# A change to a kernel

A Trainium2 kernel in raw Bass. Each change is traced through the code before it is run; then its result is given, and at the end why.

## The inputs

From the reference program:

~~~python
kernel_name = 'mk_early_fusion_d1_tok_img768_r4_4321bd'
~~~

The reference program's inputs, by name, type and shape:

~~~text
x: float32 [4, 3, 64, 64]
txt: float32 [4, 128, 192]
L0_tok_conv_w: float32 [192, 3, 4, 4]
L0_tok_conv_b: float32 [192]
L0_tok_k_w: float32 [96, 192]
L0_tok_k_b: float32 [96]
L0_tok_v_w: float32 [96, 192]
L0_tok_v_b: float32 [96]
L0_tok_q_w: float32 [96, 192]
L0_tok_q_b: float32 [96]
L0_tok_proj_w: float32 [192, 96]
L0_tok_proj_b: float32 [192]
L0_attn_Wqkv: float32 [192, 576]
L0_attn_bqkv: float32 [576]
L0_attn_Wb1: float32 [192, 128]
L0_attn_Wb2: float32 [128, 60]
L0_attn_temperature: float32 [1]
L0_attn_Wproj: float32 [192, 192]
L0_attn_bproj: float32 [192]
L0_attn_ln_w: float32 [192]
L0_attn_ln_b: float32 [192]
L0_attn_mn_w: float32 [16]
L0_attn_mn_b: float32 [16]
L0_ffn_router_w: float32 [8, 192]
L0_ffn_w1: float32 [8, 512, 192]
L0_ffn_w2: float32 [8, 192, 512]
~~~

## The kernel

This version passes the check below. Parts that the changes do not touch are left out, as marked.

~~~python
from contextlib import ExitStack
from math import log, prod
import concourse.bass as bass
from concourse import mybir
ALU = mybir.AluOpType
ACT = mybir.ActivationFunctionType
F32 = mybir.dt.float32
F16 = mybir.dt.float16
BF16 = mybir.dt.bfloat16
I32 = mybir.dt.int32
U32 = mybir.dt.uint32
AX_X = mybir.AxisListType.X
P = 128
B = 4
NI = 256
D = 192
DC = D // 2
KD = 96
NP1 = 3 * 4 * 4 + 1
CT = 3
T = B * CT
IT = NI // P
H = 12
DH = D // H
SLOT = 4 * DH
HG = P // SLOT
G = H // HG
GB = G // 2
VS = 64.0
FS = 4.0
HIDDEN = -1e30
VE = DH + 1
R = 128
E = 8
FI = 512
MC = FI // P
NS = T * 2 + E - 1
NSP = NS + 1
LEAD = 7
STEP = 8
LAG = 2
assert (NS - LEAD) % STEP == 0
WIN = STEP + LAG
WINDOWS = [0] + list(range(LEAD - LAG, NS - LAG, STEP))
assert WIN * 3 < 32 and LEAD <= WIN
NTOK = T * P
WS = 256.0
RS = 64.0
WHOLE = 1.5 * 2.0 ** 23
HALF = 0.5 - 0.5 / P
# ... lines 51 to 54 left out
XW = W2L + MC * D
STG = 2048
EPS = 1e-5
PI = 3.141592653589793
RSQRT_MAGIC = float(0x5F3759DF)
NO_TOKEN = 100000.0
def build(nc, A, x2_dram, y_dram, out):
    with ExitStack() as ctx:
        def sb(name, shape, dt=F32):
            return ctx.enter_context(nc.sbuf_tensor(name, shape, dt))
        def sem(name):
            return ctx.enter_context(nc.semaphore(name))
        bank = [ctx.enter_context(nc.psum_tensor(f"bank{i}", [P, 512], F32)) for i in range(8)]
# ... lines 68 to 98 left out
        ident = sb("ident", [P, P])
        ident16 = sb("ident16", [P, P], F16)
        ident_b = sb("ident_b", [P, P], BF16)
        hidden = sb("hidden", [P, P], BF16)
        before = sb("before", [P, P])
# ... lines 104 to 126 left out
        h, raw = hr[:, :, 0:D], hr[:, :, D:D + E]
        w_half = sb("w_half", [P, 2, 2, 3 * D + R + E], F16)
        lnw = sb("lnw", [P, 2])
        lnb = sb("lnb", [P, 2])
# ... lines 131 to 179 left out
        def carve(words):
            at[0] += words
            return late[:, at[0] - words:at[0]]
# ... lines 183 to 260 left out
        s_pr_mm = sem("pr_mm")
        s_pr_ready = sem("pr_ready")
        s_ga_ready = sem("ga_ready")
        s_dph_ready = sem("dph_ready")
# ... lines 265 to 277 left out
        s_state_mm = sem("state_mm")
        s_state32 = sem("state32")
        s_sthigh_ready = sem("sthigh_ready")
        s_state_ready = sem("state_ready")
        s_stnum_mm = sem("stnum_mm")
        s_num_mm = sem("num_mm")
        s_o_ready = sem("o_ready")
        s_var_ready = sem("var_ready")
        s_ohat_ready = sem("ohat_ready")
        s_rstd_ready = sem("rstd_ready")
        s_x2_ready = sem("x2_ready")
        s_last_oT_mm = sem("last_oT_mm")
        s_last_oT = sem("last_oT")
        s_last_proj = sem("last_proj")
        s_pair_proj = sem("pair_proj")
        s_r2_ready = sem("r2_ready")
        s_xhi_ready = sem("xhi_ready")
        s_xlo_ready = sem("xlo_ready")
        s_x2_stored = [sem(f"x2_stored{i}") for i in range(2)]
        s_w_loaded = [sem(f"w_loaded{i}") for i in range(2 * T // CT)]
        s_w_high = sem("w_high")
        s_w_low = sem("w_low")
        s_iota_ready = sem("iota_ready")
        s_ls_ready = sem("ls_ready")
        s_ex_ready = sem("ex_ready")
        s_pb_ready = sem("pb_ready")
        s_sel_ready = sem("sel_ready")
        s_sums_ready = sem("sums_ready")
        s_rank_mm = sem("rank_mm")
        s_imp_mm = sem("imp_mm")
        s_slot_ready = sem("slot_ready")
        s_onehot_ready = sem("onehot_ready")
        s_cole_ready = sem("cole_ready")
        s_colb_ready = sem("colb_ready")
        s_imp_ready = sem("imp_ready")
        s_src_mm = sem("src_mm")
        s_rows_ready = sem("rows_ready")
        s_expert_ready = sem("expert_ready")
        s_xg_clear = sem("xg_clear")
        s_gathered = [sem(f"gathered{i}") for i in range(4)]
        s_scattered = [sem(f"scattered{i}") for i in range(4)]
        s_xe_mm = sem("xe_mm")
        s_xe_ready = sem("xe_ready")
        s_up_mm = sem("up_mm")
        s_act_ready = sem("act_ready")
        s_high_ready = sem("high_ready")
        s_low_ready = sem("low_ready")
        s_actT_mm = sem("actT_mm")
        s_actT_high = sem("actT_high")
        s_actT_low = sem("actT_low")
        s_down_mm = sem("down_mm")
        s_y_ready = sem("y_ready")
        s_y_loaded = [[sem(f"y{k}_loaded{b}") for b in range(B)] for k in range(2)]
        s_gate_ready = sem("gate_ready")
        s_first_scaled = sem("first_scaled")
        s_sum_ready = sem("sum_ready")
        s_out_done = sem("out_done")
        PT = T - CT
        rows_at = {8: 0}
        st_count = lambda t: t // CT * 2 + t % CT
        def turns(lag, n):
            order = [("tr", 0), ("tr", 1)]
            for t in range(T + 2):
                order += [("tr", t + 2)] * (t + 2 < T) + [("o", t - lag)] * (0 <= t - lag < n)
            return {k: n for n, k in enumerate(order)}
        use0, use1 = turns(4, PT), turns(5, PT - 2)
        parts = {"w1a": (FI, P, W1H, W1L), "w1b": (FI, P, W1BH, W1BL), "w2": (MC * D, P, W2H, W2L)}
        jobs = [(k, e0) for k in parts for e0 in range(0, E, STG // parts[k][0])]
        FIRST = 4
        staging = [late[:, n * STG:(n + 1) * STG] if n < FIRST else early[:, n % 2 * STG:(n % 2 + 1) * STG] for n in range(len(jobs))]
        high_at = {0: 4, 3: 5, 5: 6, 8: 7}
        low_at = {2: 4, 5: 5, 7: 6}
        def staged(n, half=None):
            kind, e0 = jobs[n]
            width, _rows, high, low = parts[kind]
            ne = STG // width
            es = slice(0, ne) if half is None else slice(half * ne // 2, (half + 1) * ne // 2)
            wx_ = by_expert[:, e0 + es.start:e0 + es.stop, :]
            return (staging[n][:, 0:ne * width].rearrange("p (e c) -> p e c", c=width)[:, es, :],
                    wx_[:, :, high:high + width], wx_[:, :, low:low + width])
        def twice(t, n):
            return eb[:, t % 2, n * D:(n + 1) * D].rearrange("p (h e) -> p h e", e=DH).unsqueeze(2).broadcast_to([P, H, 2, DH])
        def half_of(t, n, low):
            heads = qk[:, t, n * H:(n + 1) * H]
            if n == 0:
                return heads[:, :, 2 * low:2 * low + 2, :]
            return heads.rearrange("p h (a b) e -> p h a b e", b=2)[:, :, :, low, :]
        num = bank[6][:, 0:H * VE].rearrange("p (h e) -> p h e", e=VE)
        yt = [v[:, 0:T * D].rearrange("p (t d) -> p t d", t=T) for v in (v32[:].rearrange("p t e -> p (t e)"), late)]
        block = ctx.enter_context(nc.Block())
        @block.sync
        def _(sp):
            for dst, src in ((cwb, A["cwb"]), (wtok, A["wtok"]), (btok, A["btok"]), (unit, A["unit"]), (pjt, A["pjt"]), (pjb, A["pjb"])):
                sp.dma_start(dst[:], src).then_inc(s_tok_loaded, 16)
            sp.dma_start(xp1, A["xp1"]).then_inc(s_img_loaded, 16)
            def weights(n):
                kind, e0 = jobs[n]
                width = parts[kind][0]
                cols = STG // width * width
                w = A[kind][:, e0 * width:e0 * width + cols]
                if kind == "w1b":
                    for r in range(2):
                        sp.dma_start(staging[n][r * 64:(r + 1) * 64, 0:cols], w).then_inc(s_w_loaded[n], 16)
                else:
                    sp.dma_start(staging[n][:, 0:cols], w).then_inc(s_w_loaded[n], 16)
            weights(0)
            for b in range(B):
                sp.dma_start(h[:, CT * b + IT, :], A["txt"][b]).then_inc(s_txt_loaded, 16)
            for dst, src_ in ((wq[:, :, 0:3 * D + R], A["wq"]), (lnw[:], A["lnw"]), (lnb[:], A["lnb"]), (bq, A["bqkv"]),
                             (wb2[:], A["wb2"]), (wp[0:DC, :, 0:D], A["wp"]), (mnw[:], A["mnw"]), (mnb[:], A["mnb"]),
                             (bp[DC:DC + 1, :], A["bproj"]), (temp[:], A["temp"]), (wr[:], A["wr"])):
                sp.dma_start(dst, src_).then_inc(s_attn_loaded, 16)
            for n in range(1, FIRST):
# ... lines 391 to 393 left out
            for v in range(2):
                sp.dma_start(w_half[D - P + v:D - P + v + 1, 1, 1, 0:3 * D], bias_half[:, v, :]).then_inc(s_bias_placed, 16)
            sp.wait_ge(s_himg_mm, B)
            for n in range(FIRST, len(jobs)):
# ... lines 398 to 416 left out
        def _(pool):
            step = [0]
            def link(ins):
                step[0] += 1
                ins.then_inc(s_pool_step, 1)
                pool.wait_ge(s_pool_step, step[0])
            pool.memset(ident[:], 0.0).then_inc(s_pool_step, 1)
            pool.memset(ident16[:], 0.0).then_inc(s_pool_step, 1)
            pool.memset(ident_b[:], 0.0).then_inc(s_pool_step, 1)
            pool.memset(hidden[:], HIDDEN).then_inc(s_pool_step, 1)
# ... lines 427 to 430 left out
            pool.wait_ge(s_pool_step, 7)
            for m in (ident, ident16, ident_b):
                pool.affine_select(out=m[:], in_=m[:], compare_op=ALU.not_equal, fill=1.0, base=0,
                                   pattern=[[-1, P]], channel_multiplier=1).then_inc(s_const_ready, 1)
# ... lines 435 to 446 left out
            pool.tensor_tensor(bias_half[:, 1, :], bq, bias_half[:, 0, :], ALU.subtract).then_inc(s_biaslow_ready, 1)
            pool.tensor_tensor(w_half[:, 1, 0, :], wq[:, 0, :], w_half[:, 0, 0, :], ALU.subtract).then_inc(s_wqlow_ready, 1)
            pool.tensor_tensor(w_half[0:D - P, 1, 1, :], wq[0:D - P, 1, :], w_half[0:D - P, 0, 1, :], ALU.subtract).then_inc(s_wqlow_ready, 1)
            def x_low(t):
                pool.wait_ge(s_xhigh_ready, 2 * (t + 1))
                pool.tensor_tensor(xs[:, t % 2, P:2 * P], xn[:, t % 2, 0:P], xs[:, t % 2, 0:P], ALU.subtract).then_inc(s_xlow_ready, 1)
                pool.tensor_tensor(xs[:, t % 2, P + D:2 * D], xn[:, t % 2, P:D], xs[:, t % 2, 2 * P:P + D], ALU.subtract).then_inc(s_xlow_ready, 1)
# ... lines 454 to 462 left out
            def gated_values(b):
                w = slice(b * CT * H, (b + 1) * CT * H)
                g_ = gate1[:].rearrange("p t h -> p (t h)")[:, w]
                pool.tensor_tensor(v32[:, w, :], v32[:, w, :], g_.unsqueeze(2).broadcast_to([P, CT * H, DH]), ALU.mult).then_inc(s_gated, 1)
            def values_low(b):
                w = slice(b * CT * H, (b + 1) * CT * H)
                pool.wait_ge(s_vhigh_ready, b + 1)
                pool.tensor_tensor(vg[:, w, 1, 0:DH], v32[:, w, :], vg[:, w, 0, 0:DH], ALU.subtract).then_inc(s_vg_ready, 1)
            def rows_low(b):
                pool.wait_ge(s_xhi_ready, 2 * (b + 1))
                xrow, xf = xr[:, b % 2 * CT:(b % 2 + 1) * CT, :], x2[:, b % 2, :, :]
                pool.tensor_tensor(xrow[:, :, P:2 * P], xf[:, :, 0:P], xrow[:, :, 0:P], ALU.subtract).then_inc(s_xlo_ready, 1)
                pool.tensor_tensor(xrow[:, :, P + D:2 * D], xf[:, :, P:D], xrow[:, :, 2 * P:P + D], ALU.subtract).then_inc(s_xlo_ready, 1)
            def state_low(t):
                pool.wait_ge(s_sthigh_ready, st_count(t) + 1)
                pool.tensor_tensor(st_half[:, t % 2, 1, :], state[:], st_half[:, t % 2, 0, :], ALU.subtract).then_inc(s_state_ready, 1)
            def normed_heads(b):
                pool.wait_ge(s_rstd_ready, b + 1)
                pool.tensor_tensor(o[:, b % 2], o[:, b % 2], nwt[:, 1, :].unsqueeze(2).broadcast_to([P, CT * H, DH]), ALU.mult).then_inc(s_ohat_ready, 1)
# ... lines 482 to 500 left out
            def gather(i):
                if i >= 4:
                    pool.wait_ge(s_xe_mm, i - 3)
                pool.indirect_dma_start(xg[:, i % 4, :], None, x2_dram, bass.IndirectOffsetOnAxis(ap=tok_row[:, i:i + 1], axis=0),
                                        bounds_check=NTOK - 1, oob_is_err=False).then_inc(s_gathered[i % 4], 16)
            def scatter(i):
                if i == 0:
                    pool.wait_ge(s_rows_ready, 2)
                pool.wait_ge(s_y_ready, i + 1)
                pool.indirect_dma_start(y_dram, bass.IndirectOffsetOnAxis(ap=dst_row[:, i:i + 1], axis=0), ye[:, i % 4, :], None,
                                        bounds_check=2 * NTOK - 1, oob_is_err=False).then_inc(s_scattered[i % 4], 16)
# ... lines 512 to 524 left out
        def _(pe):
# ... lines 526 to 543 left out
            def scores(b):
                pe.wait_ge(s_g_ready, b // 2 + 1)
                if b >= 2:
                    pe.wait_ge(s_prob_ready, IT * (b - 1))
                else:
                    pe.wait_ge(s_axt_ready, 1)
                    pe.wait_ge(s_mt_ready, 1)
                for n in range(IT):
                    q0 = b * NI + n * P
                    mm = pe.matmul(bank[b % 2][:, n * NI:(n + 1) * NI], xp1[:, q0:q0 + P], gsb[:, b * NI:(b + 1) * NI], start=True, stop=True)
                mm.then_inc(s_score_mm, 1)
            def values(i):
                pe.wait_ge(s_wv_ready, 1)
                if i >= 2:
                    pe.wait_ge(s_vp_ready, i - 1)
                for n in range(IT):
                    m0 = (i * IT + n) * P
                    mm = pe.matmul(bank[5 + i % 2][:, n * D:(n + 1) * D], xp1[:, m0:m0 + P], wv, start=True, stop=True)
                mm.then_inc(s_vp_mm, 1)
            def prob_t(b):
                pe.wait_ge(s_prob_ready, IT * (b + 1))
                if b == 0:
                    pe.wait_ge(s_const_ready, 6)
                    pe.wait_ge(s_wv_ready, 1)
                if b >= 2:
                    pe.wait_ge(s_pT_ready, b - 1)
                for n in range(IT):
                    for j in range(IT):
                        mm = pe.transpose(bank[2 + b % 2][:, j * NI + n * P:j * NI + (n + 1) * P], prob[:, b % 2, n, j * P:(j + 1) * P], ident[:])
                mm.then_inc(s_pT_mm, 1)
            def himg(b):
                pe.wait_ge(s_pT_ready, b + 1)
                if b == 0:
                    pe.wait_ge(s_vp_ready, B)
                if b >= 2:
                    pe.wait_ge(s_himg_ready, IT * (b - 1))
                for n in range(IT):
                    for j in range(IT):
                        mm = pe.matmul(bank[5 + b % 2][:, n * D:(n + 1) * D], probT[:, b % 2, j, n * P:(n + 1) * P], vs[:, b * IT + j, :],
                                       start=(j == 0), stop=(j == IT - 1))
                mm.then_inc(s_himg_mm, 1)
# ... lines 585 to 625 left out
            def x_t(t):
                pe.wait_ge(s_xlow_ready, 2 * (t + 1))
                if t >= 2:
                    pe.wait_ge(s_xT_ready, t - 1)
                else:
                    pe.wait_ge(s_prob_ready, B * IT)
                ps = bank[t % 2][:, 0:3 * P // 2].bitcast(F16)
                for j in range(3):
                    mm = pe.transpose(ps[:, j * P:(j + 1) * P], xs[:, t % 2, j * P:(j + 1) * P], ident16[:])
                mm.then_inc(s_xT_mm, 1)
            def projected(out_, t, c0, c1):
                x_, w = xT[:, t % 2], w_half[:, :, :, c0:c1]
                pe.matmul(out_, x_[:, 0], w[:, 0, 0], start=True, stop=False)
                pe.matmul(out_, x_[:, 1], w[:, 0, 0], start=False, stop=False)
                pe.matmul(out_, x_[:, 0], w[:, 1, 0], start=False, stop=False)
                pe.matmul(out_, x_[:, 2], w[:, 0, 1], start=False, stop=False)
                return pe.matmul(out_, x_[0:D - P + 2, 3], w[0:D - P + 2, 1, 1], start=False, stop=True)
            def queries_keys(t):
                pe.wait_ge(s_xT_ready, t + 1)
                if t == 0:
                    pe.wait_ge(s_wqlow_ready, 2)
                    pe.wait_ge(s_bias_placed, 32)
                    pe.wait_ge(s_ones_ready, 4)
                    pe.wait_ge(s_pT_ready, B)
                    pe.wait_ge(s_himg_ready, B * IT)
                if t >= 2:
                    pe.wait_ge(s_f32_ready, t - 1)
                projected(bank[2 + t % 2][:, 0:2 * D], t, 0, 2 * D).then_inc(s_qk_mm, 1)
            def values_hidden(t):
                if t >= 2:
                    pe.wait_ge(s_v_ready, t - 1)
                    pe.wait_ge(s_g1_ready, t - 1)
                projected(bank[4 + t % 2][:, 0:D + R + E], t, 2 * D, 3 * D + R + E).then_inc(s_vb_mm, 1)
            def hidden_t(t):
                pe.wait_ge(s_g1_ready, t + 1)
                if t >= 1:
                    pe.wait_ge(s_gT_ready, t)
                pe.transpose(bank[6][:, 0:P], g1[:, t % 2, :], ident[:]).then_inc(s_gT_mm, 1)
            def params(t):
                pe.wait_ge(s_gT_ready, t + 1)
                if t >= 1:
                    pe.wait_ge(s_pr_ready, t)
                else:
                    pe.wait_ge(s_wpr_ready, 2)
                pe.matmul(bank[7][:, 0:4 * H], g1T[:, t % 2, :], wb2[:], start=True, stop=True).then_inc(s_pr_mm, 1)
            def heads_t(t):
                if t == 0:
                    pe.wait_ge(s_xT_ready, T)
                pe.wait_ge(s_qlow_ready, t + 1)
                pe.wait_ge(s_klow_ready, t + 1)
                for half, u, full, free in ((0, use0["tr", t], s_t0_full, s_t0_free), (1, use1["tr", t], s_t1_full, s_t1_free)):
                    if u:
                        pe.wait_ge(free, u)
                    for g in range(G):
                        h0 = half * H + g * HG
                        mm = pe.transpose(bank[half][:, 0:G * P // 2].bitcast(F16)[:, g * P:(g + 1) * P], qk[:, t, h0:h0 + HG].rearrange("p h s e -> p (h s e)"), ident16[:])
                    mm.then_inc(full, 1)
            x_t(0)
            for t in range(T + 2):
                if t == T:
                    heads_t(0)
                if t < T:
                    queries_keys(t)
                    if t + 1 < T:
                        x_t(t + 1)
                    values_hidden(t)
                if 1 <= t <= T:
                    hidden_t(t - 1)
                if t >= 2:
                    params(t - 2)
            def masked_scores(t, half):
                if t:
                    pe.wait_ge(s_atlow_ready, 4 * (t - 1) + 2 * half + 2)
                elif half == 0:
                    pe.wait_ge(s_f32_ready, T)
                    pe.wait_ge(s_g1_ready, T)
                    pe.wait_ge(s_v_ready, T)
                for i in range(HG):
                    pe.matmul(bank[2 + 2 * half + i][:, 0:GB * P].rearrange("p (g l) -> p g l", g=GB), ident_b[:], hidden[:].unsqueeze(1).broadcast_to([P, GB, P]),
                              start=True, stop=False, skip_group_check=True)
                if half == 0:
                    pe.wait_ge(s_t0_free, use0["tr", t] + 1)
                    pe.wait_ge(s_t1_free, use1["tr", t] + 1)
                for g in range(half * GB, (half + 1) * GB):
                    for i in range(HG):
                        r = slice(SLOT * i, SLOT * (i + 1))
                        mm = pe.matmul(bank[2 + 2 * half + i][:, g % GB * P:(g % GB + 1) * P], kT[r, t % 2, g * P:(g + 1) * P], qT[r, t % 2, g * P:(g + 1) * P],
                                       start=False, stop=True, tile_position=(SLOT * i, 0), skip_group_check=True)
                mm.then_inc(s_at_mm, 1)
            def state_step(t):
                b, c = divmod(t, CT)
                pe.wait_ge(s_vg_ready, b + 1)
                if t == 0:
                    pe.wait_ge(s_pr_ready, T)
                else:
                    pe.wait_ge(s_state32, b * 2 + c)
                for g in range(G):
                    for v in range(2):
                        mm = pe.matmul(bank[7][:, g * HG * VE:(g + 1) * HG * VE],
                                       qk[:, t, H + g * HG:H + (g + 1) * HG].rearrange("p h s e -> p (h s e)"),
                                       vg[:, t * H + g * HG:t * H + (g + 1) * HG, v, :],
                                       start=(c == 0 and g == 0 and v == 0), stop=(c == 1 and g == G - 1 and v == 1), skip_group_check=True)
                mm.then_inc(s_state_mm, 1)
            def state_numerators(t):
                b, c = divmod(t, CT)
                if t == 0:
                    pe.wait_ge(s_gT_ready, T)
                else:
                    pe.wait_ge(s_o_ready, t)
                if c:
                    pe.wait_ge(s_state_ready, 2 * b + c)
                    for g in range(G):
                        w = slice(g * HG * VE, (g + 1) * HG * VE)
                        for v in range(2):
                            mm = pe.matmul(num[:, g * HG:(g + 1) * HG, :], qT[:, t % 2, g * P:(g + 1) * P], st_half[:, (t - 1) % 2, v, w],
                                           start=(g == 0 and v == 0), stop=False, skip_group_check=True)
                    mm.then_inc(s_stnum_mm, 1)
            def numerators(t, half):
                c = t % CT
                for n in (2 * half, 2 * half + 1):
                    i, g0 = n % 2, n // 2 * GB
                    pe.wait_ge(s_atlow_ready, 4 * t + n + 1)
                    for g in range(g0, g0 + GB):
                        hh = g * HG + i
                        for a_, v in ((0, 0), (0, 1), (1, 0)):
                            mm = pe.matmul(num[:, hh, :], at_half[:, a_, i, g, :], vg[:, t * H + hh, v, :],
                                           start=(c == 0 and n == 0 and g == 0 and a_ == 0 and v == 0), stop=(n == 3 and g == G - 1 and a_ == 1), skip_group_check=True)
                    mm.then_inc(s_num_mm, 1)
            def outputs_t(t):
                b, c = divmod(t, CT)
                pe.wait_ge(s_t0_free, use0["o", t])
                pe.wait_ge(s_ohat_ready, b + 1)
                for j in range(2):
                    mm = pe.transpose(bank[0][0:DC, j * P:(j + 1) * P],
                                      o[:, b % 2, c * H:(c + 1) * H, :].rearrange("p h e -> p (h e)")[:, j * DC:(j + 1) * DC], ident[:])
                mm.then_inc(s_t0_full, 1)
            def project(t):
                pe.wait_ge(s_t0_free, use0["o", t] + 1)
                pe.wait_ge(s_t1_free, use1["o", t])
                if t == 0:
                    pe.wait_ge(s_wpr_ready, 2)
                for j in range(2):
                    mm = pe.matmul(bank[1][:, 0:D + E], oT[0:DC + j, t % 2, j, :], wp[0:DC + j, j, :], start=(j == 0), stop=(j == 1))
                mm.then_inc(s_t1_full, 1)
            masked_scores(0, 0)
            masked_scores(0, 1)
            heads_t(1)
            state_step(0)
            state_numerators(0)
            for t in range(T + 1):
                if t < T:
                    numerators(t, 0)
                if t + 1 < T:
                    masked_scores(t + 1, 0)
                if t + 2 < T:
                    heads_t(t + 2)
                if t < T:
                    numerators(t, 1)
                if t + 1 < T:
                    masked_scores(t + 1, 1)
                if 0 <= t - 4 < PT:
                    outputs_t(t - 4)
                if 0 <= t - 5 < PT - 2:
                    project(t - 5)
                if t + 1 < T:
                    if (t + 1) % CT < 2:
                        state_step(t + 1)
                    state_numerators(t + 1)
            def last_outputs_t(i):
                mm = None
                for j in range(2):
                    c0 = i % 2 * 2 * P + j * P
                    mm = pe.transpose(bank[2 + i // 2][0:DC, c0:c0 + P],
                                      o[:, (B - 1) % 2, i * H:(i + 1) * H, :].rearrange("p h e -> p (h e)")[:, j * DC:(j + 1) * DC], ident[:])
                return mm
            def project_to(place, rows):
                mm = None
                for j in range(2):
                    mm = pe.matmul(place, rows[0:DC + j, j, :], wp[0:DC + j, j, :], start=(j == 0), stop=(j == 1))
                return mm
            def column(bk, n):
                return bank[bk][:, n * (D + E):(n + 1) * (D + E)]
            pe.wait_ge(s_atlow_ready, 4 * T)
            pe.wait_ge(s_t0_free, use0["o", PT - 1] + 1)
            project_to(column(5, 0), oT[:, (PT - 2) % 2])
            project_to(column(5, 1), oT[:, (PT - 1) % 2]).then_inc(s_pair_proj, 1)
            pe.wait_ge(s_ohat_ready, B)
            last_outputs_t(0)
            last_outputs_t(1).then_inc(s_last_oT_mm, 1)
            pe.wait_ge(s_last_oT, 1)
            project_to(column(4, 0), oT[:, 0])
            project_to(column(4, 1), oT[:, 1]).then_inc(s_last_proj, 1)
            pe.wait_ge(s_ohat_ready, B + 1)
            last_outputs_t(2).then_inc(s_last_oT_mm, 1)
            pe.wait_ge(s_last_oT, 2)
            pe.wait_ge(s_t1_free, len(use1))
            project_to(column(1, 0), oT[:, 2]).then_inc(s_last_proj, 1)
            def keep_busy(n):
                for _ in range(n):
                    pe.matmul(bank[6][:, 256:512], ident16[:], w_half[:, 0, 0, 0:256], start=False, stop=False, skip_group_check=True)
            keep_busy(40)
            pe.wait_ge(s_sel_ready, 1)
            pe.wait_ge(s_ones_ready, 1)
            ranks = bank[0][:, 0:T * E]
            pe.matmul(ranks, before[:], selsum.rearrange("p e t -> p (e t)"), start=True, stop=False)
            pe.wait_ge(s_sums_ready, 1)
            pe.matmul(bank[3][:, 0:E], ones[:], inc[:, :, T - 1], start=True, stop=True)
            pe.matmul(ranks, ones[:], inc.rearrange("p e t -> p (e t)"), start=False, stop=True).then_inc(s_rank_mm, 1)
            keep_busy(50)
            pe.wait_ge(s_colb_ready, 1)
            for n in range(2 * T):
                if n % E == 0:
                    pe.wait_ge(s_onehot_ready, n // E + 1)
                mm = pe.matmul(bank[2][:, 0:NSP], cola[:, n, :], colb[:, n, :], start=(n == 0), stop=(n == 2 * T - 1))
            mm.then_inc(s_src_mm, 1)
            pe.wait_ge(s_pb_ready, 1)
            pe.matmul(bank[5][:, 0:T * E], ones[:], pb.rearrange("p t e -> p (t e)"), start=True, stop=True).then_inc(s_imp_mm, 1)
            def rows_t(i, k, rnd, first=False):
                pe.wait_ge(s_gathered[k], 16 * (rnd + 1))
                if not first:
                    pe.wait_ge(s_xe_ready, i - 1)
                ps = bank[k % 2][:, 0:3 * P // 2].bitcast(F16)
                for j in range(3):
                    mm = pe.transpose(ps[:, j * P:(j + 1) * P], xg[:, k, j * P:(j + 1) * P], ident16[:])
                mm.then_inc(s_xe_mm, 1)
            def weights(n, count=WIN):
                word = pe.value_load(expert[0:1, bass.ds(n, 1)], min_val=0, max_val=8 ** WIN - 1)
                return [wx[:, bass.ds(pe.snap(((word >> 3 * k) & 7) * XW), XW)] for k in range(count)]
            def up(i, k, w, first=False):
                pe.wait_ge(s_xe_ready, i + 1)
                if not first:
                    pe.wait_ge(s_high_ready, i - 1)
                k %= 2
                o_ = bank[2 + k][:, :]
                pe.matmul(o_, xe[:, k, 0:P], w[:, W1H:W1H + FI], start=True, stop=False)
                pe.matmul(o_, xe[:, k, P:2 * P], w[:, W1H:W1H + FI], start=False, stop=False)
                pe.matmul(o_, xe[:, k, 0:P], w[:, W1L:W1L + FI], start=False, stop=False)
                pe.matmul(o_, xe[:, k, 2 * P:3 * P], w[:, W1BH:W1BH + FI], start=False, stop=False)
                pe.matmul(o_, xe[:, k, 2 * P:3 * P], w[:, W1BL:W1BL + FI], start=False, stop=True).then_inc(s_up_mm, 1)
            def act_t(i, k, first=False):
                pe.wait_ge(s_low_ready, i + 1)
                if not first:
                    pe.wait_ge(s_actT_high, i)
                    pe.wait_ge(s_actT_low, i)
                k %= 2
                for v, half in enumerate((acth, actl)):
                    ps = bank[6 + v][:, 0:FI // 2].bitcast(F16)
                    for m in range(MC):
                        mm = pe.transpose(ps[:, m * P:(m + 1) * P], half[:, k, m * P:(m + 1) * P], ident16[:])
                mm.then_inc(s_actT_mm, 1)
            def down(i, k, w, first=False):
                pe.wait_ge(s_actT_high, i + 1)
                pe.wait_ge(s_actT_low, i + 1)
# ... lines 879 to 917 left out
        def _(act):
            def weights_high(n):
                w, high, _low = staged(n)
                act.wait_ge(s_w_loaded[n], 16 * (2 if jobs[n][0] == "w1b" else 1))
                act.activation(high, w, ACT.Copy, scale=WS).then_inc(s_w_high, 1)
# ... lines 923 to 937 left out
            def softmax(b):
                act.wait_ge(s_nbias_ready, b + 1)
                if b >= 2:
                    act.wait_ge(s_pT_mm, b - 1)
                for n in range(IT):
                    i = b * IT + n
                    act.activation(prob[:, b % 2, n, :], bank[b % 2][:, n * NI:(n + 1) * NI], ACT.Exp, bias=nbias[:, i:i + 1],
                                   scale=KD ** -0.5, accum_out=rsum[:, i:i + 1]).then_inc(s_prob_ready, 1)
            def himg(b):
                act.wait_ge(s_himg_mm, b + 1)
                act.wait_ge(s_rinv_ready, b + 1)
                for n in range(IT):
                    i = b * IT + n
                    act.activation(h[:, b * CT + n, :], bank[5 + b % 2][:, n * D:(n + 1) * D], ACT.Copy, scale=rinv[:, i:i + 1]).then_inc(s_himg_ready, 1)
# ... lines 952 to 954 left out
            for b in range(B):
# ... lines 956 to 958 left out
                if b == 1:
                    act.wait_ge(s_wq_ready, 5)
                    act.activation(w_half[:, 0, :, :], wq, ACT.Copy).then_inc(s_wqhigh_ready, 1)
                    act.wait_ge(s_bq_ready, 1)
                    act.activation(bias_half[:, 0, :], bq, ACT.Copy).then_inc(s_wqhigh_ready, 1)
# ... lines 964 to 970 left out
            def x_high(t):
                act.wait_ge(s_xn_ready, t + 1)
                if t >= 2:
                    act.wait_ge(s_xT_mm, t - 1)
                act.activation(xs[:, t % 2, 0:P], xn[:, t % 2, 0:P], ACT.Copy).then_inc(s_xhigh_ready, 1)
                act.activation(xs[:, t % 2, 2 * P:P + D], xn[:, t % 2, P:D], ACT.Copy).then_inc(s_xhigh_ready, 1)
            x_high(0)
            x_high(1)
            for t in range(T + 2):
# ... lines 980 to 998 left out
                if t >= 2:
                    act.wait_ge(s_pr_mm, t - 1)
                    act.activation(pr[:, t - 2, :], bank[7][:, 0:4 * H], ACT.Copy, scale=sh[:, t - 2:t - 1]).then_inc(s_pr_ready, 1)
                if t < T:
                    act.wait_ge(s_f32_ready, t + 1)
# ... lines 1004 to 1007 left out
            def heads_t(t):
                if t >= 2:
                    act.wait_ge(s_at_mm, 2 * (t - 1))
                    if (t - 2) % CT:
                        act.wait_ge(s_stnum_mm, st_count(t - 2))
                act.wait_ge(s_t0_full, use0["tr", t] + 1)
                act.activation(qT[:, t % 2, :], bank[0][:, 0:G * P // 2].bitcast(F16), ACT.Copy).then_inc(s_t0_free, 1)
                act.wait_ge(s_t1_full, use1["tr", t] + 1)
                act.activation(kT[:, t % 2, :], bank[1][:, 0:G * P // 2].bitcast(F16), ACT.Copy).then_inc(s_t1_free, 1)
            act.wait_ge(s_pr_ready, T)
            act.activation(ga[:], pr[:, :, 0:2 * H], ACT.Tanh, scale=0.5).then_inc(s_ga_ready, 1)
            act.activation(gb[:], pr[:, :, 2 * H:4 * H], ACT.Tanh).then_inc(s_ga_ready, 1)
            act.wait_ge(s_dph_ready, 1)
            act.activation(gd[:], gc[:], ACT.Sin, scale=PI / 4).then_inc(s_sin_ready, 1)
            def scores_high(t, n):
                i, g0 = n % 2, n // 2 * GB
                act.wait_ge(s_at_mm, 2 * t + n // 2 + 1)
                act.activation(at_half[:, 0, i, g0:g0 + GB, :], bank[2 + n][:, 0:GB * P].rearrange("p (g l) -> p g l", g=GB), ACT.Relu).then_inc(s_athigh_ready, 1)
# ... lines 1026 to 1032 left out
            def values_high(b):
                act.wait_ge(s_gated, b + 1)
                act.activation(vg[:, b * CT * H:(b + 1) * CT * H, 0, 0:DH], v32[:, b * CT * H:(b + 1) * CT * H, :], ACT.Copy).then_inc(s_vhigh_ready, 1)
            def rows_high(b):
                act.wait_ge(s_r2_ready, (1, 2, 2, 3)[b])
                if b >= 2:
                    act.wait_ge(s_xlo_ready, 2 * (b - 1))
                for t in range(b * CT, (b + 1) * CT):
                    act.activation(x2[:, b % 2, t % CT, :], h[:, t, :], ACT.Identity, bias=nwt[:, 4, t:t + 1], scale=r2[:, t:t + 1]).then_inc(s_x2_ready, 1)
                act.wait_ge(s_x2_ready, (b + 1) * CT)
                if b >= 2:
                    act.wait_ge(s_x2_stored[b % 2], 16)
                xrow, xf = xr[:, b % 2 * CT:(b % 2 + 1) * CT, :], x2[:, b % 2, :, :]
                act.activation(xrow[:, :, 0:P], xf[:, :, 0:P], ACT.Copy).then_inc(s_xhi_ready, 1)
                act.activation(xrow[:, :, 2 * P:P + D], xf[:, :, P:D], ACT.Copy).then_inc(s_xhi_ready, 1)
            def head_outputs(t):
                b, c = divmod(t, CT)
                act.wait_ge(s_num_mm, 4 * (t + 1))
                if t >= 2:
                    act.wait_ge(s_var_ready, t - 1)
                act.activation(osq[:, t % 2], num[:, :, 0:DH], ACT.Square)
                act.activation(o[:, b % 2, c * H:(c + 1) * H, :], num[:, :, 0:DH], ACT.Copy)
                act.activation(den_sq[:, b % 2, c * H:(c + 1) * H], num[:, :, DH], ACT.Square, bias=den_eps[:, 0:1], scale=EPS ** 0.5).then_inc(s_o_ready, 1)
            def state_high(t):
                act.wait_ge(s_state32, st_count(t) + 1)
                act.activation(st_half[:, t % 2, 0, :], state[:], ACT.Copy).then_inc(s_sthigh_ready, 1)
            values_high(0)
            heads_t(1)
            state_high(0)
            for t in range(T + 1):
# ... lines 1063 to 1069 left out
                if t + 1 < T:
                    scores_high(t + 1, 2)
                    scores_high(t + 1, 3)
                if 0 <= t - 4 < PT:
                    act.wait_ge(s_t0_full, use0["o", t - 4] + 1)
                    act.activation(oT[0:DC, (t - 4) % 2, :, :].rearrange("p c n -> p (c n)"), bank[0][0:DC, 0:2 * P], ACT.Copy).then_inc(s_t0_free, 1)
# ... lines 1076 to 1091 left out
            act.wait_ge(s_rank_mm, 1)
            act.activation(xg.rearrange("p k (a n) -> p (k a) n", n=P), ident16[:].unsqueeze(1).broadcast_to([P, 4 * 2 * D // P, P]), ACT.Copy, scale=0.0).then_inc(s_xg_clear, 1)
            def silu(i, k, first=False):
                act.wait_ge(s_up_mm, i + 1)
                if not first:
                    act.wait_ge(s_low_ready, i - 1)
                    act.wait_ge(s_actT_mm, i - 1)
                act.activation(act32[:, k, :], bank[2 + k][:, :], ACT.Silu, scale=1.0 / WS).then_inc(s_act_ready, 1)
                act.activation(acth[:, k, :], bank[2 + k][:, :], ACT.Silu, scale=1.0 / WS).then_inc(s_high_ready, 1)
            def high_t(i, k, first=False):
                act.wait_ge(s_actT_mm, i + 1)
                if not first:
                    act.wait_ge(s_down_mm, i - 1)
                act.activation(actT[:, k, 0, :], bank[6][:, 0:FI // 2].bitcast(F16), ACT.Copy).then_inc(s_actT_high, 1)
# ... lines 1106 to 1120 left out
        def _(dve):
            step = [0]
            def link(ins):
                step[0] += 1
                ins.then_inc(s_step, 1)
                dve.wait_ge(s_step, step[0])
            def after(ins):
                step[0] += 1
                ins.then_inc(s_step, 1)
                return step[0]
# ... lines 1131 to 1152 left out
            dve.memset(ones[:], 1.0).then_inc(s_ones_ready, 1)
            dve.memset(w_half[D - P:D - P + 2, 1, 1, 3 * D:3 * D + R + E], 0.0).then_inc(s_ones_ready, 1)
            dve.memset(xT[D - P:D - P + 2, :, 3, :], 1.0).then_inc(s_ones_ready, 1)
            dve.memset(oT[DC:DC + 1, :, :, :], 1.0).then_inc(s_ones_ready, 1)
# ... lines 1157 to 1163 left out
            def weights_low(n, halves=(0, 1)):
                dve.wait_ge(s_w_high, n + 1)
                for half in halves:
                    w, high, low = staged(n, half)
                    ins = dve.scalar_tensor_tensor(out=low, in0=w, scalar=WS, in1=high, op0=ALU.mult, op1=ALU.subtract)
                if half == 1:
                    ins.then_inc(s_w_low, 1)
            def negmax(b):
                dve.wait_ge(s_score_mm, b + 1)
                i = b * IT
                link(dve.tensor_reduce(nmax[:, i:i + IT], bank[b % 2][:, :].rearrange("p (n m) -> p n m", n=IT), AX_X, ALU.max, negate=True))
                dve.tensor_scalar(nbias[:, i:i + IT], nmax[:, i:i + IT], KD ** -0.5, None, ALU.mult).then_inc(s_nbias_ready, 1)
# ... lines 1176 to 1178 left out
            def centred(values, mean, ready):
                heads = values.rearrange("p (h e) -> p h e", e=DH)
                link(dve.tensor_reduce(mean, heads, AX_X, ALU.add))
                dve.scalar_tensor_tensor(out=heads, in0=mean.unsqueeze(2).broadcast_to([values.shape[0], H, DH]), scalar=-1.0 / DH,
                                         in1=heads, op0=ALU.mult, op1=ALU.add).then_inc(ready, 1)
            def biases():
# ... lines 1185 to 1191 left out
                for w, scale in ((slice(0, 2 * D), FS), (slice(2 * D, 3 * D), VS)):
                    n = after(dve.tensor_scalar(bq[:, w], bq[:, w], scale, None, ALU.mult))
                n = after(dve.tensor_scalar(htemp[:], temp[:], 0.1, 2.0, ALU.max, ALU.min))
                dve.wait_ge(s_step, n)
                centred(bq[:, 2 * D:3 * D], vmean[0:1, 0, :], s_bq_ready)
# ... lines 1197 to 1204 left out
            def weight_scales():
                for c in range(2):
                    n = after(dve.tensor_scalar(wq[:, c, 2 * D:3 * D], wq[:, c, 2 * D:3 * D], lnw[:, c:c + 1], VS, ALU.mult, ALU.mult))
                    dve.tensor_scalar(wq[:, c, 0:2 * D], wq[:, c, 0:2 * D], lnw[:, c:c + 1], FS, ALU.mult, ALU.mult).then_inc(s_wq_ready, 1)
                    dve.tensor_scalar(wp[0:DC, c, 0:D], wp[0:DC, c, 0:D], mnw[:, 0:1], None, ALU.mult).then_inc(s_wp_ready, 1)
                    dve.wait_ge(s_step, n)
                    centred(wq[:, c, 2 * D:3 * D], vmean[:, c, :], s_wq_ready)
            def moments(t, src):
                link(dve.bn_stats(stat[:, t, :], src))
                link(dve.bn_aggr(mv[:, t, :], stat[:, t, :]))
            def two_norms(t0, t1):
                n = t1 - t0
                a, r = nwt[:, 0, 0:2 * n], nwt[:, 1, 0:2 * n]
                link(dve.tensor_scalar(a[:, 0:n], mv[:, t0:t1, 1], EPS, None, ALU.add))
                link(dve.scalar_tensor_tensor(out=a[:, n:2 * n], in0=a[:, 0:n], scalar=EPS, in1=mv[:, t0:t1, 1], op0=ALU.mult, op1=ALU.add))
                for _ in rsqrt_steps(r, a, 2 * n):
                    pass
                dve.tensor_copy(r12[:, t0:t1], r[:, n:2 * n])
                dve.tensor_tensor(std[:, t0:t1], a[:, n:2 * n], r[:, n:2 * n], ALU.mult)
                dve.scalar_tensor_tensor(out=nmr[:, t0:t1], in0=mv[:, t0:t1, 0], scalar=-1.0, in1=r[:, n:2 * n], op0=ALU.mult, op1=ALU.mult)
                link(dve.tensor_tensor(a[:, 0:n], r[:, 0:n], a[:, n:2 * n], ALU.mult))
                link(dve.scalar_tensor_tensor(out=sh[:, t0:t1], in0=a[:, 0:n], scalar=0.5, in1=r[:, n:2 * n], op0=ALU.mult, op1=ALU.mult))
            def prob_t(b):
                dve.wait_ge(s_prob_ready, IT * (b + 1))
                dve.reciprocal(rinv[:, b * IT:(b + 1) * IT], rsum[:, b * IT:(b + 1) * IT]).then_inc(s_rinv_ready, 1)
                dve.wait_ge(s_pT_mm, b + 1)
                if b >= 2:
                    dve.wait_ge(s_himg_mm, b - 1)
                dve.tensor_copy(probT[:, b % 2, :, :].rearrange("p a n -> p (a n)"), bank[2 + b % 2][:, :]).then_inc(s_pT_ready, 1)
            def image_moments(b):
                for n in range(IT):
                    dve.wait_ge(s_himg_ready, b * IT + n + 1)
                    moments(b * CT + n, h[:, b * CT + n, :])
# ... lines 1238 to 1256 left out
            def normalize(t):
                if t >= 2:
                    dve.wait_ge(s_xlow_ready, 2 * (t - 1))
                dve.tensor_scalar(xn[:, t % 2, :], h[:, t, :], r12[:, t:t + 1], nmr[:, t:t + 1], ALU.mult, ALU.add).then_inc(s_xn_ready, 1)
            def x_t(t):
                dve.wait_ge(s_xT_mm, t + 1)
                if t >= 2:
                    dve.wait_ge(s_vb_mm, t - 1)
                ps = bank[t % 2][:, 0:3 * P // 2].bitcast(F16)
                dve.tensor_copy(xT[0:D - P, t % 2, 3, :], ps[0:D - P, 2 * P:3 * P])
                dve.tensor_copy(xT[:, t % 2, 0:3, :].rearrange("p c n -> p (c n)"), ps).then_inc(s_xT_ready, 1)
# ... lines 1268 to 1274 left out
            def queries_low(t):
                dve.wait_ge(s_fhigh_ready, 2 * t + 1)
                dve.tensor_tensor(half_of(t, 0, 1), twice(t, 0), half_of(t, 0, 0), ALU.subtract).then_inc(s_qlow_ready, 1)
            for t in range(T):
# ... lines 1279 to 1282 left out
                dve.wait_ge(s_exp_ready, t + 1)
                link(dve.tensor_scalar(eb[:, t % 2, :], eb[:, t % 2, :], FS, None, ALU.min))
                dve.scalar_tensor_tensor(out=eb[:, t % 2, :], in0=bank[2 + t % 2][:, 0:2 * D], scalar=0.0,
                                         in1=eb[:, t % 2, :], op0=ALU.max, op1=ALU.add).then_inc(s_f32_ready, 1)
# ... lines 1287 to 1299 left out
            def scores_low(t, n):
                i, g0 = n % 2, n // 2 * GB
                dve.wait_ge(s_athigh_ready, 4 * t + n + 1)
                dve.scalar_tensor_tensor(out=at_half[:, 1, i, g0:g0 + GB, :], in0=bank[2 + n][:, 0:GB * P].rearrange("p (g l) -> p g l", g=GB), scalar=0.0,
                                         in1=at_half[:, 0, i, g0:g0 + GB, :], op0=ALU.max, op1=ALU.subtract).then_inc(s_atlow_ready, 1)
# ... lines 1305 to 1320 left out
            def second_norm(b0, b1):
                ts = slice(b0 * CT, b1 * CT)
                n_ = (b1 - b0) * CT
                va, r, nm = nwt[:, 2, 0:n_], r2[:, ts], nwt[:, 4, ts]
                n = after(dve.tensor_scalar(va, mv[:, ts, 1], EPS, None, ALU.add))
                yield
                dve.wait_ge(s_step, n)
                yield from rsqrt_steps(r, va, n_, sq=nwt[:, 2, T:T + n_])
                dve.scalar_tensor_tensor(out=nm, in0=mv[:, ts, 0], scalar=-1.0, in1=r, op0=ALU.mult, op1=ALU.mult).then_inc(s_r2_ready, 1)
            def head_var(t):
                b, c = divmod(t, CT)
                dve.wait_ge(s_o_ready, t + 1)
                dve.tensor_reduce(nwt[:, 3 * (b % 2), c * H:(c + 1) * H], osq[:, t % 2], AX_X, ALU.add).then_inc(s_var_ready, 1)
# ... lines 1334 to 1351 left out
            def tile_sum(tt):
                u = use1["o", tt]
                dve.wait_ge(s_t1_full, u + 1)
                dve.tensor_tensor(hr[:, tt, :], bank[1][:, 0:D + E], hr[:, tt, :], ALU.add).then_inc(s_t1_free, 1)
                yield
                dve.wait_ge(s_t1_free, u + 1)
                n = after(dve.bn_stats(stat[:, tt, :], h[:, tt, :]))
                yield
                dve.wait_ge(s_step, n)
                n = after(dve.bn_aggr(mv[:, tt, :], stat[:, tt, :]))
                yield
                dve.wait_ge(s_step, n)
            def go_on(chain):
                next(chain, None)
            def finish(chain):
                for _ in chain:
                    pass
            def state_product(t):
                n = st_count(t)
                dve.wait_ge(s_state_mm, n + 1)
                if n:
                    dve.wait_ge(s_state_ready, n)
                dve.tensor_tensor(state[:], bank[7][:, 0:H * VE],
                                  headmask[:].rearrange("p g h e -> p (g h e)"), ALU.mult).then_inc(s_state32, 1)
            for n in range(1, 4):
                scores_low(0, n)
# ... lines 1378 to 1380 left out
            def together(one, other):
                for _ in one:
                    go_on(other)
            def pair_sum():
                ts = slice(PT - 2, PT)
                dve.wait_ge(s_pair_proj, 1)
                n = after(dve.tensor_tensor(hr[:, ts, :], bank[5][:, 0:2 * (D + E)].rearrange("p (t d) -> p t d", t=2), hr[:, ts, :], ALU.add))
                yield
                dve.wait_ge(s_step, n)
                for t in range(PT - 2, PT):
                    n = after(dve.bn_stats(stat[:, t, :], h[:, t, :]))
                    yield
                dve.wait_ge(s_step, n)
                for t in range(PT - 2, PT):
                    n = after(dve.bn_aggr(mv[:, t, :], stat[:, t, :]))
                yield
# ... lines 1397 to 1433 left out
            def bt(v, n=E):
                return v.unsqueeze(2).broadcast_to([P, T, n])
            def be(v):
                return v.unsqueeze(1).broadcast_to([P, T, E])
            def pair_rows():
                yield from pair_sum()
                yield from second_norm(1, B - 1)
# ... lines 1441 to 1444 left out
            dve.wait_ge(s_last_proj, 1)
            n_last = after(dve.tensor_tensor(hr[:, PT:T - 1, :], bank[4][:, 0:2 * width].rearrange("p (t d) -> p t d", t=2), hr[:, PT:T - 1, :], ALU.add))
            go_on(rows)
            dve.wait_ge(s_step, n_last)
            for t in range(PT, T - 1):
                dve.bn_stats(stat[:, t, :], h[:, t, :])
                go_on(rows)
# ... lines 1452 to 1455 left out
            def first_of(eq, dst):
                n = after(dve.tensor_tensor(eq, eq, be(iota_e[:]), ALU.mult))
                yield
                dve.wait_ge(s_step, n)
                n = after(dve.tensor_reduce(mx, eq, AX_X, ALU.min))
                yield
                dve.wait_ge(s_step, n)
                n = after(dve.tensor_tensor(dst, be(iota_e[:]), bt(mx), ALU.is_equal))
                yield
                dve.wait_ge(s_step, n)
# ... lines 1466 to 1491 left out
            def last_rows():
                n = after(dve.bn_stats(stat[:, T - 1, :], h[:, T - 1, :]))
                yield
                dve.wait_ge(s_step, n)
                for t in range(PT, T):
                    n = after(dve.bn_aggr(mv[:, t, :], stat[:, t, :]))
                yield
                dve.wait_ge(s_step, n)
                yield from second_norm(B - 1, B)
# ... lines 1501 to 1540 left out
            dve.tensor_tensor(dst_row[:], src[:, 3, :], src[:, 2, :], ALU.add).then_inc(s_rows_ready, 1)
            link(dve.tensor_scalar(expf[:], expf[:], float(E - 1), None, ALU.min))
            for n, i in enumerate(WINDOWS):
                ins = dve.tensor_tensor(packf[:, n, :], expf[:, i:i + WIN], pow8[:], ALU.mult)
# ... lines 1545 to 1553 left out
            def rows_t(i, k, first=False):
                dve.wait_ge(s_xe_mm, i + 1)
                if not first:
                    dve.wait_ge(s_up_mm, i - 1)
                dve.tensor_copy(xe[:, k, :], bank[k][:, 0:3 * P // 2].bitcast(F16)).then_inc(s_xe_ready, 1)
            def low(i, k, first=False):
                dve.wait_ge(s_high_ready, i + 1)
                if not first:
                    dve.wait_ge(s_actT_mm, i - 1)
                dve.tensor_tensor(actl[:, k, :], act32[:, k, :], acth[:, k, :], ALU.subtract).then_inc(s_low_ready, 1)
            def low_t(i, k, first=False):
                dve.wait_ge(s_actT_mm, i + 1)
                if not first:
                    dve.wait_ge(s_down_mm, i - 1)
                dve.tensor_copy(actT[:, k, 1, :], bank[7][:, 0:FI // 2].bitcast(F16)).then_inc(s_actT_low, 1)
            def result(i, k, rnd=None):
                dve.wait_ge(s_down_mm, i + 1)
                if rnd is not None:
                    dve.wait_ge(s_scattered[k], 16 * rnd)
                dve.tensor_scalar(ye[:, k, :], bank[4 + k % 2][:, 0:D], 1.0 / WS, None, ALU.mult).then_inc(s_y_ready, 1)
# ... lines 1574 to 1619 left out
def kernel(**inputs):
# ... lines 1621 to 1631 left out
    lay = {
# ... lines 1633 to 1646 left out
        "mnw": np.tile(a["L0_attn_mn_w"], DC // DH)[:, None],
        "mnb": np.tile(a["L0_attn_mn_b"], DC // DH)[:, None],
# ... lines 1649 to 1657 left out
    aps = {k: nc.dram_tensor(f"in_{k}", arrays[f"in_{k}"].shape, F32, kind="ExternalInput").ap() for k in lay}
    x2_dram = nc.dram_tensor("x2_rows", (NTOK, 2 * D), F16, kind="Internal").ap()
    y_dram = nc.dram_tensor("y_rows", (2 * NTOK, D), F32, kind="Internal").ap()
    out = nc.dram_tensor("out_0", (B, CT * P, D), F32, kind="ExternalOutput").ap()
# ... lines 1662 to 1665 left out
~~~

## The check

Each version is built for the chip and then run in the instruction-level simulator with its race detector on. The run must end, and the outputs must be finite and agree with the reference within bounds. A version can fail by a data race, a semaphore race, a deadlock, NaN or inf, wrong values, a read of memory that it has not written, or a refusal by the build. The simulator fills memory that was never written with NaN and refuses most reads of bytes that still belong to an earlier tile.

## Change 1, to the kernel above

~~~diff
--- before.py
+++ after.py
@@ -334,6 +334,7 @@
         s_out_done = sem("out_done")
         PT = T - CT
         rows_at = {8: 0}
+        waits_at = {1: 12, 4: 9, 10: 10}
         st_count = lambda t: t // CT * 2 + t % CT
         def turns(lag, n):
             order = [("tr", 0), ("tr", 1)]
@@ -693,6 +694,9 @@
                     hidden_t(t - 1)
                 if t >= 2:
                     params(t - 2)
+            def keep_busy(n):
+                for _ in range(n):
+                    pe.matmul(bank[7][:, 256:512], ident16[:], w_half[:, 0, 0, 0:256], start=False, stop=False, skip_group_check=True)
             def masked_scores(t, half):
                 if t:
                     pe.wait_ge(s_atlow_ready, 4 * (t - 1) + 2 * half + 2)
@@ -770,6 +774,8 @@
             masked_scores(0, 0)
             masked_scores(0, 1)
             heads_t(1)
+            pe.wait_ge(s_pr_ready, T)
+            keep_busy(24)
             state_step(0)
             state_numerators(0)
             for t in range(T + 1):
@@ -783,10 +789,13 @@
                     numerators(t, 1)
                 if t + 1 < T:
                     masked_scores(t + 1, 1)
+                if 0 <= t - 5 < PT - 2:
+                    project(t - 5)
+                if t in waits_at:
+                    pe.wait_ge(s_state32, st_count(min(t, T - 2)) + 1)
+                    keep_busy(waits_at[t])
                 if 0 <= t - 4 < PT:
                     outputs_t(t - 4)
-                if 0 <= t - 5 < PT - 2:
-                    project(t - 5)
                 if t + 1 < T:
                     if (t + 1) % CT < 2:
                         state_step(t + 1)
@@ -820,9 +829,6 @@
             pe.wait_ge(s_last_oT, 2)
             pe.wait_ge(s_t1_free, len(use1))
             project_to(column(1, 0), oT[:, 2]).then_inc(s_last_proj, 1)
-            def keep_busy(n):
-                for _ in range(n):
-                    pe.matmul(bank[6][:, 256:512], ident16[:], w_half[:, 0, 0, 0:256], start=False, stop=False, skip_group_check=True)
             keep_busy(40)
             pe.wait_ge(s_sel_ready, 1)
             pe.wait_ge(s_ones_ready, 1)
~~~

### Trace

1. Hunks in order.
 - `waits_at = {1: 12, 4: 9, 10: 10}` is a Python table.
 - `keep_busy` moves up in the PE body and its target changes from bank 6 to bank 7, columns 256:512.
 - Before `state_step(0)` come `pe.wait_ge(s_pr_ready, T)` and 24 filler matmuls.
 - In the loop, `project(t - 5)` moves ahead of `outputs_t(t - 4)`. Between them, at t = 1, 4, 10, stand a wait on `s_state32` and fillers.
 - The later definition goes; `keep_busy(40)` and `keep_busy(50)` now hit bank 7.

2. Filler operands. `ident16[:]` is F16 [128,128] and `w_half[:, 0, 0, 0:256]` is F16 [128,256]. The output is 256 fp32 columns in one bank, legal for the PE. `queries_keys(0)` on the same queue waited `s_wqlow_ready` 2, which follows the ACT write of the high half. `heads_t` already used `ident16`. Both operands are written in time.

3. Who owns bank 7? `params` writes columns 0:48; `state_step` writes 0:H*VE = 12*17 = 204; `act_t` uses 0:256 as F16 later. Fillers begin at 256, so no column is shared, but the bank is, and the Trainium skill's PSUM page makes a PE write beside a DVE or ACT access of one bank and quadrant a collision, disjoint columns included. Each filler run must therefore be fenced from readers.

4. First run. ACT reads bank 7 in `act.activation(pr[:, t - 2, :], bank[7][:, 0:4 * H], ...).then_inc(s_pr_ready, 1)`, 12 times in all. The new wait is for 12, so every such read is done. DVE's first `state_product` waits `s_state_mm` 1, raised by `state_step(0)`, which is behind the fillers on the PE. Matmuls complete in program order by the TensorE page. This run is fenced on both sides.

5. Loop runs. `st_count(t)` = t//3*2 + t%3. At t=1 the wait is 2; at t=4 it is 4; at t=10, min(10,10) gives 7+1 = 8. State steps issued by then: t=1 has steps 0,1 (2); t=4 has 0,1,3,4 (4); t=10 has 8. So each wait covers every product of issued steps, and t+1 = 2, 5, 11 has remainder 2, so no step follows at once. No reader of bank 7 is outstanding.

6. Do fillers spoil the accumulated state? A group starts at c=0 and ends at c=1. Fillers at t = 1, 4, 10 come after the c=1 step, and where a group follows, its `start=(c == 0 ...)` clears the bank's bits. The first run precedes group 0. With `start=False`, does the first filler add to NaN? `params(11)` with start=True cleared the bits of bank 7 over all four quadrants, so the first filler overwrites; nobody reads those columns. Sums stay intact.

7. Does the new wait deadlock? At the end of iteration t=1, `state_numerators(2)` already waits `s_state_ready` 2; t=4 waits 4, t=10 waits 8. Each needs the same product, then ACT and Pool halves. The requirement was thus in the old queue; the only PE work that slides behind the new wait is `outputs_t(0)` at t=4 and `outputs_t(6)` at t=10. A cycle needs the DVE, ahead of product 4 or 10, to wait on something ACT issues after its `s_t0_full` wait of that iteration. The DVE loop (1397 to 1433 and nearby) and ACT 1076 to 1091 are left out. The printed `state_high(0)` before the ACT loop puts product 0 before the loop too, which suggests product t falls in iteration t-1; this is support, not proof.

8. Swap of `project` and `outputs_t`. `project(t-5)` waits `s_t0_free` use0["o",t-5]+1, from the previous iteration's copy, and `s_t1_free` use1["o",t-5], after `heads_t(t+2)`; neither needs `outputs_t(t-4)`. Banks 0 and 1 keep separate counters, so `turns` still matches. `oT[(t-5)%2]` is read earlier, before the next copy to that half. At t=5, project(0) reads half 0 while outputs_t(1) feeds half 1. `tile_sum` gets its input sooner.

9. Tail. At `keep_busy(40)` all 8 products are done by the t=10 wait. `keep_busy(50)` meets no reader of bank 7 in the printed lines. `act_t` follows on the PE, and ACT and DVE read after `s_actT_mm`. Bank 6 loses a writer.

10. Forecast: the riskiest access is the filler write into bank 7 beside `state_product`, closed by `pe.wait_ge(s_state32, st_count(min(t, T - 2)) + 1)`. The remaining doubt is the unseen order in step 7. A pass is expected.

Verdict before the run: it passes the check (chance of passing: 88 in 100).

### Result

The version passed the check. It also gave the right result on a Trainium2 chip.

## Why change 1 passed

A near version failed with a data race:

~~~text
PsumBankConflict: PSUM bank conflict (core 0): Activation READ(bank6) and the earlier PE WRITE(bank6) both use PSUM bank 6, partitions 0-31, and nothing orders them: the earlier instruction is PE instruction #498 and engine Activation is only synchronized with PE instructions through #478.
Prior Instruction I-1228 :  PE Matmult out=[dt.float32@bank6_set+256:[[512, 128], [1, 256]]] in=[dt.float16@w_half_set:[[2848, 128], [1, 256]], dt.float16@ident16_set:[[128, 128], [1, 128]]] start_tensor_calc=False stop_tensor_calc=False tile_size=(128, 128) tile_position=(0, 0) 
[cut]
~~~

From that version to this one:

~~~diff
--- before.py
+++ after.py
@@ -335,5 +335,5 @@
         PT = T - CT
         rows_at = {8: 0}
-        waits_at = {1: 12, 3: 6, 4: 9, 10: 10}
+        waits_at = {1: 12, 4: 9, 10: 10}
         st_count = lambda t: t // CT * 2 + t % CT
         def turns(lag, n):
@@ -697,5 +697,5 @@
             def keep_busy(n):
                 for _ in range(n):
-                    pe.matmul(bank[6][:, 256:512], ident16[:], w_half[:, 0, 0, 0:256], start=False, stop=False, skip_group_check=True)
+                    pe.matmul(bank[7][:, 256:512], ident16[:], w_half[:, 0, 0, 0:256], start=False, stop=False, skip_group_check=True)
             def masked_scores(t, half):
                 if t:
@@ -775,4 +775,5 @@
             masked_scores(0, 1)
             heads_t(1)
+            pe.wait_ge(s_pr_ready, T)
             keep_busy(24)
             state_step(0)
@@ -791,5 +792,7 @@
                 if 0 <= t - 5 < PT - 2:
                     project(t - 5)
-                keep_busy(waits_at.get(t, 0))
+                if t in waits_at:
+                    pe.wait_ge(s_state32, st_count(min(t, T - 2)) + 1)
+                    keep_busy(waits_at[t])
                 if 0 <= t - 4 < PT:
                     outputs_t(t - 4)
~~~

The place most likely to break is the filler's PE write into a PSUM bank that another engine is still reading. The Trainium skill's PSUM page makes a PE write and an ACT or DVE access of one bank and quadrant a collision even at disjoint columns, so columns 256:512 protect nothing by themselves.

In this version bank 7 has two reader groups near the fillers. ACT's copies into `pr` are closed by `pe.wait_ge(s_pr_ready, T)`, and DVE's `state_product` by `pe.wait_ge(s_state32, st_count(min(t, T - 2)) + 1)`. That wait asks for 2, 4 and 8 at t = 1, 4, 10, which equals the state steps issued by then. The next product, where one follows, waits on `s_state_mm` from a later `state_step`, behind the fillers.

The near version wrote the fillers to `bank[6][:, 256:512]` and called `keep_busy(waits_at.get(t, 0))` with no wait. Its message shows an ACT read of bank 6 and a PE Matmult at `bank6_set+256` that nothing orders. The reader is likely `head_outputs`, which reads `num` in bank 6 after `s_num_mm`; in the loop that increment comes before the fillers of the same iteration, so it does not order them. The differing lines move the bank, add both waits and drop the six fillers at t = 3.

The trace in hindsight. The forecast was right. Steps 4 and 5 decided it: 12 copies into `pr` awaited, and 2, 4, 8 products awaited against 2, 4, 8 steps issued. Step 6 holds: the fillers fall before group 0 or after a c=1 step, and where a group follows, its `start=(c == 0 and g == 0 and v == 0)` clears the bank's bits next. Step 7 left the deadlock question partly on left-out ACT and DVE lines; the pass settles it for the simulator's run. Step 9 rested `keep_busy(50)` on printed lines only; the pass settles that there too.

To carry over. When filler matmuls are added to a PSUM bank, list every ACT and DVE access to that whole bank, whatever the columns, and check that the PE waits on a count that covers those accesses before the filler and that the next access waits on the last filler or a later matmul.
